# A change to a kernel

A Trainium2 kernel in raw Bass. Each change is traced through the code before it is run; then its result is given, and at the end why.

## The inputs

The reference program's inputs, by name, type and shape:

~~~text
L0_attn_x: float32 [4, 1024, 128]
L0_attn_W_in: float32 [256, 128]
L0_attn_W_state: float32 [128, 128]
L0_attn_W_dt: float32 [128, 128]
L0_attn_b_dt: float32 [128]
L0_attn_A_log: float32 [128]
L0_attn_W_C: float32 [128, 128]
L0_attn_D: float32 [128]
L0_attn_W_out: float32 [128, 128]
L0_ffn_gate_w: float32 [128, 8]
L0_ffn_gate_b: float32 [8]
L0_ffn_w1: float32 [8, 128, 512]
L0_ffn_b1: float32 [8, 512]
L0_ffn_w2: float32 [8, 512, 128]
L0_ffn_b2: float32 [8, 128]
L0_ffn_ln_g: float32 [128]
L0_ffn_ln_b: float32 [128]
L1_attn_xw: float32 [128]
L1_attn_rW: float32 [128, 128]
L1_attn_kW: float32 [128, 128]
L1_attn_vW: float32 [128, 128]
L1_attn_gW: float32 [128, 128]
L1_attn_r_la: float32 [64, 128]
L1_attn_r_lb: float32 [128, 64]
L1_attn_r_ll: float32 [128]
L1_attn_k_la: float32 [64, 128]
L1_attn_k_lb: float32 [128, 64]
L1_attn_k_ll: float32 [128]
L1_attn_v_la: float32 [64, 128]
L1_attn_v_lb: float32 [128, 64]
L1_attn_v_ll: float32 [128]
L1_attn_g_la: float32 [64, 128]
L1_attn_g_lb: float32 [128, 64]
L1_attn_g_ll: float32 [128]
L1_attn_d_la: float32 [64, 128]
L1_attn_d_lb: float32 [128, 64]
L1_attn_d_ll: float32 [128]
L1_attn_ln_w: float32 [8]
L1_attn_ln_b: float32 [8]
L1_attn_oW: float32 [128, 128]
L1_attn_init_state: float32 [16, 8, 8]
L1_attn_u: float32 [128]
L1_ffn_wg: float32 [8, 128]
L1_ffn_w1: float32 [8, 256, 128]
L1_ffn_w3: float32 [8, 256, 128]
L1_ffn_w2: float32 [8, 128, 256]
~~~

## The kernel

This version passes the check below. Parts that the changes do not touch are left out, as marked.

~~~python
from contextlib import ExitStack
import concourse.bass as bass
from concourse import mybir
F32 = mybir.dt.float32
F32R = mybir.dt.float32r
I32 = mybir.dt.int32
AX = mybir.AxisListType
ALU = mybir.AluOpType
ACT = mybir.ActivationFunctionType
P = 128
D = 128
NB, SEQ = 4, 1024
TOK = NB * SEQ
TILE = 512
SUB = TILE // P
NT = TOK // TILE
PAIRS = NT // 2
# ... lines 18 to 23 stand in the diff
TEMP = 0.9
# ... lines 25 to 27 left out
TOP = 2
GROUPS = TOK // P
PART_GROUPS = (8, 16, 8)
PARTS = len(PART_GROUPS)
MOST = max(PART_GROUPS)
GROUP0 = [sum(PART_GROUPS[:p]) for p in range(PARTS + 1)]
BODY = 4
UNROLL = 2
PART_TILES = [(g * P * TOP + E * (P - 1)) // P for g in PART_GROUPS]
PART_TILES[-1] += -sum(PART_TILES) % BODY
TILE0 = [sum(PART_TILES[:p]) for p in range(PARTS + 1)]
NTILES = TILE0[PARTS]
LO_ROW = 32
# ... lines 41 to 50 left out
LA = {"r": (0, 0), "k": (0, 1), "v": (1, 0), "g": (1, 1), "d": (2, 0)}
class Steps:
    def __init__(self, eng, sem, before, held=None):
        self.eng, self.sem, self.before, self.held, self.n = eng, sem, before, held, 0
    def step(self, ins):
        ins.then_inc(self.sem, 1)
        self.n += 1
    def settle(self):
        self.eng.wait_ge(self.sem, self.before + self.n)
    def settle_apart(self):
        self.settle()
        self.eng.sem_inc(self.held, 1)
class Layer:
# ... lines 64 to 66 left out
    def sb(self, name, shape, dt=F32):
        return self.ctx.enter_context(self.nc.sbuf_tensor(f"{self.name}_{name}", shape, dt))
    def bank(self, name):
        return self.ctx.enter_context(self.nc.psum_tensor(f"{self.name}_{name}", [P, TILE], F32))
    def sem(self, name):
        self.sems.append(self.nc.alloc_semaphore(name=f"{self.name}_{name}"))
        return self.sems[-1]
# ... lines 74 to 78 left out
def of_tile(x, t):
    return x[:, bass.ds(t * SUB, SUB), :]
def of_group(x, t, s):
    return x[:, bass.ds(t * SUB + s, 1), :].rearrange("p a d -> p (a d)")
# ... lines 83 to 91 stand in the diff
        raw_cols = raw_la[LORA:LORA + COLS, 2, :]
        banks = [L.bank(f"bank{k}") for k in range(8)]
# ... lines 94 to 106 stand in the diff
        squares = [(raw_sq[:, k, :], P, P) for k in range(len(SQUARES))]
        squares += [(raw_la[:, k, :] if k < 2 else raw_la[0:LORA + COLS, k, :], P if k < 2 else LORA + COLS, P) for k in range(3)]
        squares += [(raw_lb[:, k, :] if k < 2 else raw_lb[:, k, 0:LORA], P, P if k < 2 else LORA) for k in range(3)]
        outs = [res["sqT"][:, k, :] for k in range(len(SQUARES))]
# ... lines 111 to 118 stand in the diff
            def small(dst, src):
                sp.dma_start(dst, src).then_inc(small_in, 16)
# ... lines 121 to 128 stand in the diff
            small(res["before"][:, :], ins["const_before"])
            small(res["tile_start"][:, :], ins["const_tile_start"])
            small(res["gate_bias"][:, :], row(ins["L0_ffn_gate_b"]).broadcast_to([P, E]))
# ... lines 132 to 136 left out
            sp.wait_ge(ready, 1)
            sp.dma_start(slots_x.rearrange("(t p) d -> p t d", p=P), res["zeros"][:, :, :].broadcast_to([P, NTILES, D]))\
              .then_inc(later["slots_zeroed"], 16)
            for n, w in (("raw_s1", "L1_ffn_w1"), ("raw_s3", "L1_ffn_w3")):
                sp.dma_start(res[n][:, :, :], ins[w].rearrange("e (c p) h -> p (e c) h", p=P)).then_inc(later["swiglu_in"], 16)
            sp.dma_start(res["raw_s2"][:, :, :], ins["L1_ffn_w2"].rearrange("e h i -> h e i")).then_inc(later["swiglu_in"], 16)
            sp.wait_ge(x_in, 16)
        @block.gpsimd
        def _(pool):
            pool.memset(res["zeros"][:, :, :], 0.0)
            pool.memset(res["ones"][:, :], 1.0).then_inc(ready, 1)
            for n in VECTORS:
                pool.dma_start(raw_cols[COL[n]:COL[n] + 1, :], row(ins[n])).then_inc(vectors_in, 16)
            pool.dma_start(raw_cols[COL_WG:COL_WG + E, :], ins["L1_ffn_wg"]).then_inc(vectors_in, 16)
# ... lines 151 to 165 left out
            pool.tensor_tensor(res["head_centre"][:, :], ident[:, :], res["head_mean"][:, :], ALU.subtract).then_inc(misc, 1)
        @block.scalar
# ... lines 168 to 175 stand in the diff
                extra(raw_sq[:, 2 + k, :], ins[n])
            for q in LORAS:
                pair, half = LA[q]
# ... lines 179 to 187 stand in the diff
        @block.tensor
        def _(pe):
            pe.wait_ge(small_in, 16 * total_small)
            pe.wait_ge(vectors_in, 16 * (len(VECTORS) + 1))
            for k, (src, rows, cols) in enumerate(squares):
                if k >= 8:
                    pe.wait_ge(emptied, k - 7)
                pe.transpose(banks[k % 8][0:cols, 0:rows], src, ident[0:rows, 0:rows]).then_inc(turned, 1)
        @block.vector
        def _(dve):
# ... lines 198 to 213 stand in the diff
                                res["sqT"][:, SQ["vW"], :].rearrange("p (h j) -> p h j", j=HD)[:, :, j:j + 1]
                                .broadcast_to([P, HEADS, HD]))
def swiglu_weights(nc, res, ident, swiglu_in):
# ... lines 217 to 253 stand in the diff
        t1 = L.sb("t1", [P, 1])
        t2 = L.sb("t2", [P, 1])
        t3 = L.sb("t3", [P, 1])
# ... lines 257 to 261 left out
        def _(act):
# ... lines 263 to 266 left out
            act.activation(t3[:, :], t2[:, :], ACT.Ln, bias=1.0).then_inc(acted, 1)
# ... lines 268 to 270 left out
        def _(dve):
            dve.wait_ge(acted, 3)
# ... lines 273 to 279 stand in the diff
    QUADS = [g // SUB for g in PART_GROUPS]
# ... lines 281 to 289 stand in the diff
    base = res["e_temp"] if gelu else res["e_one"]
    with ExitStack() as ctx:
        L = Layer(nc, ctx, name)
# ... lines 293 to 296 left out
        G = object()
        lg, cut, first, mask, weight, gate = (each(n, G, E) for n in ("lg", "cut", "first", "mask", "weight", "gate"))
# ... lines 299 to 306 left out
        picked = each("picked", TOP, G, E)
# ... lines 308 to 333 stand in the diff
        var_ready, rstd_ready = L.sem("var_ready"), L.sem("rstd_ready")
        xn_ready = L.sem("xn_ready")
        xt_ps, xt_copied, xt_used = L.sem("xt_ps"), L.sem("xt_copied"), L.sem("xt_used")
        diff_ready, e2_ready = L.sem("diff_ready"), L.sem("e2_ready")
# ... lines 338 to 351 stand in the diff
        gates_ready = L.sem("gates_ready")
# ... lines 353 to 357 left out
        SENT = [16 * g * TOP for g in PART_GROUPS]
        group = lambda t, p: t[:, GROUP0[p]:GROUP0[p + 1]]
        def run(eng, body, beside, breaks=(), prepare=lambda i: None):
            i = 0
            while i < ITERS:
                n = i
                while n < ITERS - 1 and n > 0 and n not in beside and (n == i or n not in breaks):
# ... lines 365 to 410 stand in the diff
                n = QUAD0[p] + q
                pe.wait_ge(xn_ready, n + 1)
                if p == PARTS - 1:
# ... lines 414 to 417 left out
            def logits(p, q):
                n = QUAD0[p] + q
                pe.wait_ge(xt_copied, QUAD0[p + 1] if counts[p] is side else n + 1)
# ... lines 421 to 424 left out
            def count_tokens(p):
                pe.wait_ge(mask_ready, p + 1)
                chosen = mask[p][:, :, :].rearrange("p g e -> p (g e)")
                w = CW[p]
# ... lines 429 to 496 stand in the diff
                        turn_set(i * 2 + 2, 0, i + 1)
                    for part in beside.get(j, []):
# ... lines 499 to 510 stand in the diff
                    turn_tokens(p, q)
                    if q:
                        logits(p, q - 1)
# ... lines 514 to 519 stand in the diff
                           4: {0: at(logits, 2, 0) + at(logits, 2, 1), 3: at(count_tokens, 2)}},
# ... lines 521 to 541 stand in the diff
                for g in range(q * SUB, (q + 1) * SUB):
                    last = act.activation(back[p][0][:, g, :], back[p][0][:, g, :], ACT.Copy, scale=own[p][:, 0, g:g + 1])
                last.then_inc(lower_scaled, 1)
            def copy_tokens(p, q):
# ... lines 546 to 548 left out
                act.copy(xT[:, n % 2, :], early[p][q][:, :]).then_inc(xt_copied, 1)
            def body(i, first, last, beside, _ready):
# ... lines 551 to 578 stand in the diff
        def _(dve):
            ch = Steps(dve, chain, 0, held)
            def stats(p):
# ... lines 582 to 589 left out
                dve.tensor_scalar(group(ve, p), mv[:, GROUP0[p]:GROUP0[p + 1], 1], EPS, None, ALU.add).then_inc(var_ready, 1)
# ... lines 591 to 639 left out
            def places(p):
# ... lines 641 to 673 left out
                dve.tensor_scalar(index[p][:, :, :], place[p][:, :, :], -1.0, None, ALU.add).then_inc(index_ready, 1)
            def table(p):
# ... lines 676 to 680 left out
                tile_expert = expert[:, LAG + TILE0[p]:LAG + TILE0[p + 1]]
                ch.step(dve.tensor_reduce(tile_expert, ended[:, 0:tiles, :], AX.X, ALU.add))
# ... lines 683 to 688 stand in the diff
                for d in reversed(range(DIGITS - 1)):
                    to = packed[:, d % 2, lo:hi] if d else words[:, lo:hi]
                    ins = dve.scalar_tensor_tensor(to, so_far, float(E), digit(d), ALU.mult, ALU.add)
                    if d:
                        ch.step(ins)
                        ch.settle()
# ... lines 695 to 731 stand in the diff
                gs = range(q * SUB, (q + 1) * SUB)
# ... lines 733 to 740 left out
                if not gelu:
                    xt = x[:, GROUP0[p] + q * SUB:GROUP0[p] + (q + 1) * SUB, :]
                    dve.scalar_tensor_tensor(xt, y[0][:, wide, :], 0.5, xt, ALU.mult, ALU.add).then_inc(combined, 1)
            def norm(p, q):
# ... lines 745 to 757 left out
                dve.tensor_scalar(ve2[p][:, wide], mv2[p][:, wide, 1], EPS, None, ALU.add).then_inc(var2, 1)
            def finish(p, q):
# ... lines 760 to 769 left out
                ch.step(dve.tensor_tensor(y[0][:, wide, :], y[1][:, wide, :], res["post_g"][:, :].rearrange("p (a d) -> p a d", a=1)
                                          .broadcast_to([P, SUB, D]), ALU.mult))
                ch.settle()
                if q == 0:
# ... lines 774 to 787 stand in the diff
# ... lines 788 to 792 left out
# ... lines 793 to 799 stand in the diff
                            5: {2: at(places, 2), 3: at(table, 2)},
                            8: {1: at(gates, 0)},
                            9: {1: at(gates, 1)},
                            10: {1: at(gates, 2)},
                            13: {0: at(combine, 0, 0), 1: at(norm, 0, 0), 2: at(combine, 0, 1), 3: at(norm, 0, 1)},
                            14: {1: at(finish, 0, 0), 3: at(finish, 0, 1)},
# ... lines 806 to 813 stand in the diff
# ... lines 814 to 819 left out
        def _(pool):
# ... lines 821 to 826 left out
            def send(p):
                pool.wait_ge(index_ready, p + 1)
                for g in range(PART_GROUPS[p]):
                    for k in range(TOP):
                        pool.indirect_dma_start(slots_x[:, :], bass.IndirectOffsetOnAxis(index[p][:, k, g:g + 1], 0),
                                                xn[:, GROUP0[p] + g, :], None).then_inc(sent[p], 16)
# ... lines 833 to 836 left out
            def fetch(p, q):
                for g in range(q * SUB, (q + 1) * SUB):
                    for k in range(TOP):
                        pool.indirect_dma_start(back[p][k][:, g, :], None, slots_y[0:TILE0[p + 1] * P, :],
                                                bass.IndirectOffsetOnAxis(index[p][:, k, g:g + 1], 0)).then_inc(came[p][q], 16)
# ... lines 842 to 879 left out
def state_space(nc, x, res, ident):
# ... lines 881 to 883 left out
    with ExitStack() as ctx:
        L = Layer(nc, ctx, "ssm")
# ... lines 886 to 901 left out
        def _(pe):
# ... lines 903 to 927 left out
        def _(act):
# ... lines 929 to 950 left out
        def _(dve):
# ... lines 952 to 1014 left out
        def _(pool):
# ... lines 1016 to 1019 left out
def receptance(nc, x, res, ident, block_diag):
# ... lines 1021 to 1023 left out
    with ExitStack() as ctx:
        L = Layer(nc, ctx, "rwkv")
# ... lines 1026 to 1037 left out
        S = {}
# ... lines 1039 to 1050 left out
        def _(pe):
            with pe.Fori(0, STEPS_OF_TIME) as k:
# ... lines 1053 to 1065 left out
                def expand(n, p):
                    pair, half = LA[p]
# ... lines 1068 to 1125 left out
        def _(act):
# ... lines 1127 to 1172 left out
        def _(dve):
# ... lines 1174 to 1241 left out
                    dve.tensor_tensor(y[b], bank_b[b][:, :], v[b][:, :], ALU.add).then_inc(S["y_done"], 1)
# ... lines 1243 to 1258 left out
        def _(pool):
            with pool.Fori(0, STEPS_OF_TIME) as k:
# ... lines 1261 to 1263 left out
                for n, p in enumerate(LORAS):
                    for b in range(NB):
                        pool.wait_ge(S["scaled"], k * (NP * NB) + n * NB + b + 1)
                        pool.tensor_tensor(q[p][b][:, :], q[p][b][:, :], mid(b), ALU.add).then_inc(S["xin_ready"], 1)
                for j in range(HD):
                    n = k * (HD * NB) + j * NB
                    for b in range(NB):
# ... lines 1271 to 1273 left out
                        pool.tensor_tensor(T(b, 2), tw[b][:, j % 2, 0:TILE], q["r"][b][:, :], ALU.mult).then_inc(S["m_done"], 1)
def store(nc, x, out):
    with ExitStack() as ctx:
        stored = Layer(nc, ctx, "store").sem("stored")
        block = ctx.enter_context(nc.Block())
        @block.sync
        def _(sp):
            sp.dma_start(out.rearrange("b (g p) d -> p (b g) d", p=P), x[:, :, :]).then_inc(stored, 16)
            sp.wait_ge(stored, 16)
def build(nc, ins, out, layers=6):
    with ExitStack() as ctx:
        def sb(name, shape, dt=F32):
            return ctx.enter_context(nc.sbuf_tensor(name, shape, dt))
        x = sb("x", [P, NT * SUB, D])
        ident = sb("ident", [P, P])
        block_diag = sb("block_diag", [P, P])
        res = {}
        for n, shape in (("sqT", [P, len(SQUARES), P]), ("laT", [P, 3, P]), ("lbT", [P, 3, P]),
# ... lines 1292 to 1294 left out
                         ("gate0", [P, E]), ("before", [P, P]), ("ones", [P, P]), ("tile_start", [1, max(PART_TILES)]), ("zeros", [P, 1, D]),
# ... lines 1296 to 1322 stand in the diff
            if layers > 4:
                receptance(nc, x, res, ident, block_diag)
# ... lines 1325 to 1327 left out
_INS = ["L0_attn_x", "L0_attn_W_in", "L0_attn_W_state", "L0_attn_W_dt", "L0_attn_b_dt", "L0_attn_A_log", "L0_attn_W_C",
# ... lines 1329 to 1334 left out
def kernel(**inputs):
# ... lines 1336 to 1341 left out
    given = {n: _np.ascontiguousarray(inputs[n]) for n in _INS}
    given["const_ident"] = _np.eye(P, dtype=_np.float32)
# ... lines 1344 to 1349 stand in the diff
    out = nc.dram_tensor("out_x", (NB, SEQ, D), F32, kind="ExternalOutput").ap()
# ... lines 1351 to 1353 left out
~~~

## The check

Each version is built for the chip and then run in the instruction-level simulator with its race detector on. The run must end, and the outputs must be finite and agree with the reference within bounds. A version can fail by a data race, a semaphore race, a deadlock, NaN or inf, wrong values, a read of memory that it has not written, or a refusal by the build. The simulator fills memory that was never written with NaN and refuses most reads of bytes that still belong to an earlier tile.

## Change 1, to the kernel above

~~~diff
--- before.py
+++ after.py
@@ -18,6 +18,8 @@
 E = 8
 FF = 512
 FI = 256
+WIDE = FF + FF // P
+assert 2 * FI == FF
 HEADS, HD = 16, 8
 LORA = 64
 EPS = 1e-5
@@ -83,9 +85,7 @@
 def setup(nc, ins, x, res, ident, block_diag, slots_x, later):
     with ExitStack() as ctx:
         L = Layer(nc, ctx, "setup")
-        raw1 = L.sb("raw1", [P, E, FF])
-        raw2 = L.sb("raw2", [P, E * FF // P, D])
-        raw_bias = L.sb("raw_bias", [LO_ROW + 1, E * (FF + D)])
+        raw_bias = L.sb("raw_bias", [LO_ROW + 1, E * D])
         raw_sq = L.sb("raw_sq", [P, len(SQUARES), P])
         raw_la = L.sb("raw_la", [P, 3, P])
         raw_lb = L.sb("raw_lb", [P, 3, P])
@@ -94,13 +94,11 @@
         small_in = L.sem("small_in")
         vectors_in = L.sem("vectors_in")
         x_in = L.sem("x_in")
-        gelu_in = [L.sem("gelu_in1"), L.sem("gelu_in2")]
         bias_in = L.sem("bias_in")
         cleared = L.sem("cleared")
         ready = L.sem("ready")
         turned = L.sem("turned")
         emptied = L.sem("emptied")
-        high = L.sem("high")
         split = L.sem("split")
         misc = L.sem("misc")
         block = ctx.enter_context(nc.Block())
@@ -111,8 +109,6 @@
         outs += [res["laT"][:, k, :] if k < 2 else res["laT"][:, k, 0:LORA + COLS] for k in range(3)]
         outs += [res["lbT"][:, k, :] if k < 2 else res["lbT"][0:LORA, k, :] for k in range(3)]
         n_small = len(squares)
-        gelu_parts = [(raw1[:, :, :], res["w1h"][:, :, :], res["w1l"][:, :, :]),
-                      (raw2[:, :, :], res["w2"][:, :, 0, :], res["w2"][:, :, 1, :])]
         total_small = 8 + 2 + (len(SQUARES) - 1 + 2 * len(LORAS) + 1)
         @block.sync
         def _(sp):
@@ -121,8 +117,7 @@
             sp.dma_start(x[:, :, :], ins["L0_attn_x"].rearrange("b (g p) d -> p (b g) d", p=P)).then_inc(x_in, 16)
             sp.wait_ge(cleared, 1)
             for r in (0, LO_ROW):
-                sp.dma_start(raw_bias[r:r + 1, 0:E * FF], ins["L0_ffn_b1"].rearrange("(a e) f -> a (e f)", a=1)).then_inc(bias_in, 16)
-                sp.dma_start(raw_bias[r:r + 1, E * FF:], ins["L0_ffn_b2"].rearrange("(a e) f -> a (e f)", a=1)).then_inc(bias_in, 16)
+                sp.dma_start(raw_bias[r:r + 1, :], ins["L0_ffn_b2"].rearrange("(a e) f -> a (e f)", a=1)).then_inc(bias_in, 16)
             small(ident[:, :], ins["const_ident"])
             small(block_diag[:, :], ins["const_block"])
             small(res["gate0"][:, :], ins["L0_ffn_gate_w"])
@@ -168,8 +163,6 @@
         def _(act):
             def extra(dst, src):
                 act.dma_start(dst, src).then_inc(small_in, 16)
-            act.dma_start(raw1[:, :, :], ins["L0_ffn_w1"].rearrange("e d f -> d e f")).then_inc(gelu_in[0], 16)
-            act.dma_start(raw2[:, :, :], ins["L0_ffn_w2"].rearrange("e (c p) d -> p (e c) d", p=P)).then_inc(gelu_in[1], 16)
             extra(raw_sq[:, 0:2, :], ins["L0_attn_W_in"].rearrange("(a p) d -> p a d", p=P))
             for k, n in enumerate(("L0_attn_W_state", "L0_attn_W_dt", "L0_attn_W_C", "L0_attn_W_out", "L1_attn_rW",
                                    "L1_attn_kW", "L1_attn_vW", "L1_attn_gW", "L1_attn_oW")):
@@ -179,9 +172,9 @@
                 extra(raw_la[half * LORA:(half + 1) * LORA, pair, :], ins[f"L1_attn_{q}_la"])
                 extra(raw_lb[:, pair, half * LORA:(half + 1) * LORA], ins[f"L1_attn_{q}_lb"])
             extra(res["state0"][:, :], ins["L1_attn_init_state"].rearrange("h i j -> (h i) j"))
-            for k, (src, hi, _lo) in enumerate(gelu_parts):
-                act.wait_ge(gelu_in[k], 16)
-                act.copy(hi, src).then_inc(high, 1)
+            act.dma_start(res["w1"][:, :, 0:FF], ins["L0_ffn_w1"].rearrange("e d f -> d e f")).then_inc(later["gelu_in"], 16)
+            act.dma_start(res["w1"][:, :, FF:WIDE], ins["b1_columns"]).then_inc(later["gelu_in"], 16)
+            act.dma_start(res["w2"][:, :, :], ins["L0_ffn_w2"].rearrange("e (c p) d -> p (e c) d", p=P)).then_inc(later["gelu_in"], 16)
             for k, (dst, (src, rows, cols)) in enumerate(zip(outs, squares)):
                 act.wait_ge(turned, k + 1)
                 act.copy(dst, banks[k % 8][0:cols, 0:rows]).then_inc(emptied, 1)
@@ -198,16 +191,13 @@
             dve.memset(raw_bias[:, :], 0.0).then_inc(cleared, 1)
             dve.wait_ge(ready, 1)
             dve.tensor_copy(res["bias_ones"][:, :], res["ones"][0:LO_ROW + 1, :])
-            dve.wait_ge(bias_in, 64)
+            dve.wait_ge(bias_in, 32)
             lo = slice(LO_ROW, LO_ROW + 1)
             dve.tensor_copy(res["bias"][:, :], raw_bias[:, :]).then_inc(split, 1)
             dve.wait_ge(split, 1)
             dve.tensor_tensor(raw_bias[lo, :], raw_bias[lo, :], res["bias"][lo, :].bitcast(F32), ALU.subtract).then_inc(split, 1)
             dve.wait_ge(split, 2)
             dve.tensor_copy(res["bias"][lo, :], raw_bias[lo, :])
-            for k, (src, hi, lo) in enumerate(gelu_parts):
-                dve.wait_ge(high, k + 1)
-                dve.tensor_tensor(lo, src, hi.bitcast(F32), ALU.subtract)
             dve.wait_ge(emptied, n_small)
             for j in range(HD):
                 dve.tensor_copy(res["v_each"][:, j, :].rearrange("p (h i) -> p h i", i=HD),
@@ -217,37 +207,40 @@
     with ExitStack() as ctx:
         L = Layer(nc, ctx, "swiglu_weights")
         banks = [L.bank(f"bank{k}") for k in range(8)]
-        turned, emptied, high = L.sem("turned"), L.sem("emptied"), L.sem("high")
+        turned = L.sem("turned")
+        emptied = [L.sem("emptied_even"), L.sem("emptied_odd")]
         jobs = []
         for half, raw in enumerate(("raw_s1", "raw_s3")):
             for k in range(0, E * FI // P, 4):
                 e = slice(k * P // FI, (k + 4) * P // FI)
-                jobs.append(([res[raw][:, k + j, :] for j in range(4)], res["s13h"][:, e, half, :], res["s13l"][:, e, half, :]))
+                jobs.append(([res[raw][:, k + j, :] for j in range(4)], res["s13"][:, e, half * FI:(half + 1) * FI]))
         for k in range(0, E * FI // P, 4):
             jobs.append(([res["raw_s2"][:, (k + j) // 2, ((k + j) % 2) * P:((k + j) % 2 + 1) * P] for j in range(4)],
-                         res["s2"][:, k:k + 4, 0, :], res["s2"][:, k:k + 4, 1, :]))
+                         res["s2"][:, k:k + 4, :]))
         block = ctx.enter_context(nc.Block())
         def bank_as(k, like):
             return banks[k % 8][:, :].rearrange("p (c d) -> p c d", d=like.shape[-1])
         @block.tensor
         def _(pe):
             pe.wait_ge(swiglu_in, 48)
-            for k, (srcs, _hi, _lo) in enumerate(jobs):
+            for k, (srcs, _dst) in enumerate(jobs):
                 if k >= 8:
-                    pe.wait_ge(emptied, k - 7)
+                    pe.wait_ge(emptied[k % 2], (k - 8) // 2 + 1)
                 for j, src in enumerate(srcs):
                     last = pe.transpose(banks[k % 8][:, j * P:(j + 1) * P], src, ident[:, :])
                 last.then_inc(turned, 1)
         @block.scalar
         def _(act):
-            for k, (_src, hi, _lo) in enumerate(jobs):
+            for k in range(0, len(jobs), 2):
+                dst = jobs[k][1]
                 act.wait_ge(turned, k + 1)
-                act.copy(hi, bank_as(k, hi)).then_inc(high, 1)
+                act.copy(dst, bank_as(k, dst)).then_inc(emptied[0], 1)
         @block.vector
         def _(dve):
-            for k, (_src, hi, lo) in enumerate(jobs):
-                dve.wait_ge(high, k + 1)
-                dve.tensor_tensor(lo, bank_as(k, lo), hi.bitcast(F32), ALU.subtract).then_inc(emptied, 1)
+            for k in range(1, len(jobs), 2):
+                dst = jobs[k][1]
+                dve.wait_ge(turned, k + 1)
+                dve.tensor_copy(dst, bank_as(k, dst)).then_inc(emptied[1], 1)
 def rates(nc, res):
     with ExitStack() as ctx:
         L = Layer(nc, ctx, "rates")
@@ -273,7 +266,7 @@
             dve.scalar_tensor_tensor(t1[:, :], a_log, 0.0, t3[:, :], ALU.max, ALU.add).then_inc(summed, 1)
             dve.wait_ge(summed, 1)
             dve.tensor_scalar(res["neg_rate"][:, :], t1[:, :], RATE_EPS, -1.0, ALU.add, ALU.mult).then_inc(summed, 1)
-def mixture(nc, name, kind, x, res, ident, slots_x, slots_y, slots_zeroed=None):
+def mixture(nc, name, kind, x, res, ident, slots_x, slots_y, slots_zeroed=None, weights_in=None):
     gelu = kind == "gelu"
     F = FF if gelu else FI
     CH = F // P
@@ -281,9 +274,10 @@
     QUAD0 = [g // SUB for g in GROUP0]
     SET = BODY // 2
     ITERS = NTILES // BODY
-    TURN_LAG, LAG, RING = (1, 2, 2) if gelu else (2, 4, 4)
-    DIGITS = LAG + BODY
-    assert ITERS * BODY == NTILES and E ** DIGITS <= 2 ** 24
+    LAG, RING = (1, 2) if gelu else (2, 4)
+    BANKS = BODY
+    DIGITS = UNROLL * BODY
+    assert ITERS * BODY == NTILES and E ** DIGITS <= 2 ** 24 and LAG <= SET
     upto = lambda p: TILE0[p] // BODY
     ROUND = 1.5 * 2 ** 23
     gate_w = res["gate0"][:, :] if gelu else res["cols"][:, COL_WG:COL_WG + E]
@@ -308,26 +302,24 @@
         index = [L.sb(f"index{p}", [P, TOP, PART_GROUPS[p]], I32) for p in range(PARTS)]
         xT = L.sb("xT", [P, 2, TILE])
         ended = L.sb("ended", [1, max(PART_TILES), E])
-        expert = L.sb("expert", [1, LAG + NTILES])
+        expert = L.sb("expert", [1, LAG + NTILES + BODY])
+        expert_int = L.sb("expert_int", [1, NTILES], I32)
         packed = L.sb("packed", [1, 2, ITERS])
         words = L.sb("words", [1, ITERS], I32)
         xs = L.sb("xs", [P, BODY, D])
-        xTh = [L.sb(f"xTh{k}", [P, SET, P], F32R) for k in range(2)]
-        xTl = [L.sb(f"xTl{k}", [P, SET, P], F32R) for k in range(2)]
+        xsT = [L.sb(f"xsT{k}", [P, SET, P]) for k in range(2)]
+        weights = L.sb("weights", [P, BODY, WIDE if gelu else FF])
         hid = L.sb("hid", [P, RING, F])
-        sil = None if gelu else L.sb("sil", [P, 2, F])
-        hTh = L.sb("hTh", [P, RING, F], F32R)
-        hTl = L.sb("hTl", [P, RING, F], F32R)
+        sil = None if gelu else L.sb("sil", [P, BANKS, F])
         ys = [L.sb(f"ys{k}", [P, SET, D]) for k in range(2)]
         st2, mv2, ve2, rstd2 = each("st2", G, 6), each("mv2", G, 2), each("ve2", G), each("rstd2", G)
         back = [[xn[:, k * g:(k + 1) * g, :] for k in range(TOP)] for g in PART_GROUPS[:-1]]
         back.append([t[:, :, :].rearrange("p a b -> p (a b)").rearrange("p (g d) -> p g d", d=D) for t in (hid, xT)])
         turn = L.bank("turn")
-        hb = [L.bank(f"hb{k}") for k in range(2)]
-        tb = [L.bank(f"tb{k}") for k in range(2)]
+        hb = [L.bank(f"hb{k}") for k in range(BANKS)]
         ob = [L.bank(f"ob{k}") for k in range(2)]
         side = L.bank("side")
-        early = [hb, tb + [side, turn], [side, side]]
+        early = [hb[0:2], hb[2:4] + [side, turn], [side, side]]
         counts = [ob[0], ob[1], side]
         CW = [g * E for g in PART_GROUPS]
         chain, held = L.sem("dve_chain"), L.sem("held")
@@ -338,14 +330,13 @@
         mask_ready, counted = L.sem("mask_ready"), L.sem("counted")
         index_ready, table_ready = L.sem("index_ready"), L.sem("table_ready")
         sent = [L.sem(f"sent{p}") for p in range(PARTS)]
-        loaded = L.sem("loaded")
+        loaded = [L.sem(f"loaded{k}") for k in range(2)]
+        weights_ready = [L.sem(f"weights_ready{j}") for j in range(BODY)]
         turned = L.sem("turned")
-        xh_ready, split_done = L.sem("xh_ready"), L.sem("split_done")
+        set_ready = L.sem("set_ready")
         h_ready = L.sem("h_ready")
         sil_ready = L.sem("sil_ready")
         hid_ready = L.sem("hid_ready")
-        h_turned = L.sem("h_turned")
-        hh_ready, hl_ready = L.sem("hh_ready"), L.sem("hl_ready")
         out_ready, y_done = L.sem("out_ready"), L.sem("y_done")
         stored = [L.sem(f"stored{k}") for k in range(2)]
         came = [[L.sem(f"came{p}_{q}") for q in range(QUADS[p])] for p in range(PARTS)]
@@ -365,46 +356,72 @@
                     n += 1
                 if i in breaks:
                     breaks[i]()
-                times = (n - i) // UNROLL
-                if times > 1:
-                    with eng.Fori(0, times) as k:
-                        at = [k * UNROLL + (i + u) for u in range(UNROLL)]
-                        ready = [prepare(a) for a in at]
-                        for a, r in zip(at, ready):
-                            body(a, False, False, {}, r)
-                    i += times * UNROLL
+                turns = (n - i) // UNROLL
+                if turns > 1:
+                    with eng.Fori(0, turns) as k:
+                        ready = prepare(k * UNROLL + i)
+                        for u in range(UNROLL):
+                            body(k * UNROLL + (i + u), False, False, {}, (ready, u))
+                    i += turns * UNROLL
                 else:
-                    body(i, i == 0, i == ITERS - 1, beside.get(i, {}), prepare(i))
+                    body(i, i == 0, i == ITERS - 1, beside.get(i, {}), (prepare(i), 0))
                     i += 1
         @block.sync
         def _(sp):
-            BEHIND = LAG // SET
-            def load(i):
-                sp.dma_start(xs[:, :, :], slots_x[bass.ds(i * (BODY * P), BODY * P), :].rearrange("(j p) d -> p j d", p=P))\
-                  .then_inc(loaded, 16)
-            def store(k, odd, done):
-                sp.wait_ge(y_done, done)
+            SETS = NTILES // SET
+            w1 = res["w1" if gelu else "s13"]
+            def load(k, half):
+                sp.dma_start(xs[:, half * SET:(half + 1) * SET, :],
+                             slots_x[bass.ds(k * (SET * P), SET * P), :].rearrange("(j p) d -> p j d", p=P)).then_inc(loaded[half], 16)
+            def experts_of(i):
+                _, experts = nc.values_load_multi_w_load_instructions(
+                    expert_int[0:1, bass.ds(i * BODY, BODY)], engines=[mybir.EngineType.SP], min_val=0, max_val=E - 1)
+                return experts
+            def fill(j, e):
+                sp.dma_start(weights[:, j, :], w1[:, bass.ds(e, 1), :].rearrange("p a f -> p (a f)")).then_inc(weights_ready[j], 16)
+            def store(k, odd):
+                sp.wait_ge(y_done, k * SET + SET + 2)
                 sp.dma_start(slots_y[bass.ds(k * (SET * P), SET * P), :].rearrange("(j p) d -> p j d", p=P), ys[odd][:, :, :])\
                   .then_inc(stored[odd], 16)
-            def body(i):
-                sp.wait_ge(turned, i * 2 + 2)
-                load(i + 1)
-                for k in range(2):
-                    store(i * 2 + (k - BEHIND), (k - BEHIND) % 2, (i * 2 + (k - BEHIND + 1)) * SET + 2)
+            def body(i, first=False, load_odd=True, load_even=True, fills=True):
+                if load_odd:
+                    sp.wait_ge(turned, i * 2 + 2)
+                    load(i * 2 + 3, 1)
+                if fills:
+                    experts = experts_of(i + 1)
+                for j in range(BODY):
+                    if fills:
+                        sp.wait_ge(hid_ready, i * BODY + (j + 1 + BANKS))
+                        fill(j, experts[j])
+                    if j == 1 and not first:
+                        store(i * 2 - 1, 1)
+                    if j == 2 and load_even:
+                        sp.wait_ge(turned, i * 2 + 3)
+                        load(i * 2 + 4, 0)
+                store(i * 2, 0)
             sp.wait_ge(sent[0], SENT[0])
-            load(0)
-            sp.wait_ge(turned, 2)
-            load(1)
-            for k in range(2 - BEHIND):
-                store(k, k % 2, (k + 1) * SET + 2)
-            with sp.Fori(0, upto(1) - 2) as k:
-                body(k + 1)
-            for p in range(1, PARTS):
-                sp.wait_ge(sent[p], SENT[p])
-                with sp.Fori(0, upto(p + 1) - upto(p)) as k:
-                    body(k + (upto(p) - 1))
-            for k in range((ITERS - 1) * 2 - BEHIND, NTILES // SET):
-                store(k, k % 2, (k + 1) * SET + 2)
+            load(0, 0)
+            load(1, 1)
+            if weights_in:
+                sp.wait_ge(weights_in, 48)
+            sp.wait_ge(table_ready, 1)
+            for j, e in enumerate(experts_of(0)):
+                fill(j, e)
+            sp.wait_ge(turned, 1)
+            load(2, 0)
+            body(0, first=True)
+            i = 1
+            for p in range(1, PARTS + 1):
+                to = -(-(TILE0[p] - 2 * BODY - 1) // BODY) if p < PARTS else ITERS - 2
+                with sp.Fori(0, to - i) as k:
+                    body(k + i)
+                i = to
+                if p < PARTS:
+                    sp.wait_ge(sent[p], SENT[p])
+                    sp.wait_ge(table_ready, p + 1)
+            body(ITERS - 2, load_even=False)
+            body(ITERS - 1, load_odd=False, load_even=False, fills=False)
+            store(SETS - 1, 1)
         @block.tensor
         def _(pe):
             def turn_tokens(p, q):
@@ -429,68 +446,43 @@
                 pe.matmul(counts[p][:, w:2 * w], res["before"][:, :], chosen, start=True, stop=True)
                 pe.matmul(counts[p][:, 2 * w:3 * w], res["ones"][:, :], chosen, start=True, stop=True).then_inc(counted, 1)
             def turn_set(k, half, load):
-                pe.wait_ge(loaded, load * 16 + 16)
-                pe.wait_ge(split_done, k + 1)
+                pe.wait_ge(loaded[half], load * 16 + 16)
+                pe.wait_ge(set_ready, k + 1)
                 for j in range(SET):
                     last = pe.transpose(turn[:, j * P:(j + 1) * P], xs[:, half * SET + j, :], ident[:, :])
                 last.then_inc(turned, 1)
-            def first_products(s, j, k, e):
+            def first_products(s, j, i):
                 if j % SET == 0:
-                    pe.wait_ge(split_done, k + 2)
+                    pe.wait_ge(set_ready, i * 2 + (j // SET + 2))
+                pe.wait_ge(weights_ready[j], i * 16 + 16)
                 pe.wait_ge(hid_ready, s + 1)
-                xh, xl = (t[j // SET][:, j % SET, :] for t in (xTh, xTl))
-                o = hb[j % 2]
-                if gelu:
-                    flat = lambda w: w[:, bass.ds(e, 1), :].rearrange("p a f -> p (a f)")
-                    w1h, w1l = flat(res["w1h"]), flat(res["w1l"])
-                    pe.matmul(o[:, :], xh, w1h, start=True, stop=False)
-                    pe.matmul(o[:, :], xh, w1l, start=False, stop=False)
-                    pe.matmul(o[:, :], xl, w1h, start=False, stop=False)
-                    last = pe.matmul(o[:, :], res["bias_ones"][:, :], res["bias"][:, bass.ds(e * FF, FF)], start=False, stop=True)
-                else:
-                    wh, wl = (res[n][:, bass.ds(e, 1), :, :].rearrange("p a k f -> p (a k f)") for n in ("s13h", "s13l"))
-                    pe.matmul(o[:, :], xh, wh, start=True, stop=False)
-                    pe.matmul(o[:, :], xh, wl, start=False, stop=False)
-                    last = pe.matmul(o[:, :], xl, wh, start=False, stop=True)
+                for c in range(FF // P):
+                    last = pe.matmul(hb[j][:, c * P:(c + 1) * P], weights[:, j, c * P:(c + 1) * P], xsT[j // SET][:, j % SET, :],
+                                     start=True, stop=True)
                 last.then_inc(h_ready, 1)
-            def turn_hidden(s, j):
-                r, o = j % RING, tb[j % 2]
-                pe.wait_ge(hid_ready, s + 3)
-                pe.wait_ge(hl_ready, s + 1)
-                for c in range(CH):
-                    last = pe.transpose(o[:, c * P:(c + 1) * P], hid[:, r, c * P:(c + 1) * P], ident[:, :])
-                last.then_inc(h_turned, 1)
             def second_products(s, j, e):
-                pe.wait_ge(hl_ready, s + 3)
+                pe.wait_ge(hid_ready, s + (1 + BANKS))
                 pe.wait_ge(y_done, s + 1)
                 r, o = j % RING, ob[j % 2]
-                w2 = res["w2" if gelu else "s2"][:, :, :, :].rearrange("p (e c) h d -> p e c (h d)", e=E)
-                at = lambda c, n: w2[:, bass.ds(e, 1), c, 0:n].rearrange("p a d -> p (a d)")
-                cs = lambda c: slice(c * P, (c + 1) * P)
+                w2 = res["w2" if gelu else "s2"][:, :, :].rearrange("p (e c) d -> p e c d", e=E)
+                if gelu:
+                    pe.matmul(o[:, 0:D], res["bias_ones"][:, :], res["bias"][:, bass.ds(e * D, D)], start=True, stop=False)
                 for c in range(CH):
-                    if c:
-                        pe.matmul(o[:, D:2 * D], hTl[:, r, cs(c - 1)], at(c - 1, D),
-                                  start=False, stop=False)
-                    if c == CH - 1:
-                        pe.matmul(o[:, D:2 * D], hTl[:, r, cs(c)], at(c, D),
-                                  start=False, stop=False)
-                        if gelu:
-                            pe.matmul(o[:, 0:D], res["bias_ones"][:, :], res["bias"][:, bass.ds(e * D + E * FF, D)],
-                                      start=False, stop=False)
-                    last = pe.matmul(o[:, 0:2 * D], hTh[:, r, cs(c)], at(c, 2 * D),
-                                     start=c == 0, stop=c == CH - 1)
+                    last = pe.matmul(o[:, 0:D], hid[:, r, c * P:(c + 1) * P], w2[:, bass.ds(e, 1), c, :].rearrange("p a d -> p (a d)"),
+                                     start=not gelu and c == 0, stop=c == CH - 1)
                 last.then_inc(out_ready, 1)
             def word_of(i):
                 return pe.value_load(words[0:1, bass.ds(i, 1)], min_val=0, max_val=E ** DIGITS - 1)
-            def body(i, first, last, beside, word):
-                expert_of = lambda d: pe.snap((word >> (3 * d)) & (E - 1), min_val=0, max_val=E - 1)
+            def body(i, first, last, beside, ready):
+                word, u = ready
+                expert_of = lambda d: pe.snap((word >> (3 * (u * BODY + d))) & (E - 1), min_val=0, max_val=E - 1)
                 for j in range(BODY):
                     s = i * BODY + j
                     if j == 0:
                         turn_set(i * 2 + 1, 1, i)
-                    first_products(s, j, i * 2 + j // SET, expert_of(j + LAG))
-                    if not (first and j < TURN_LAG):
-                        turn_hidden(s - TURN_LAG, j - TURN_LAG)
+                    first_products(s, j, i)
+                    if first and j == LAG + 1:
+                        pe.wait_ge(table_ready, 2)
                     if not (first and j < LAG):
                         second_products(s - LAG, j - LAG, expert_of(j))
                     if j == 2 and not last:
@@ -499,12 +491,9 @@
                         part()
                 if last:
                     for d in range(LAG):
-                        if d < TURN_LAG:
-                            turn_hidden(NTILES - TURN_LAG + d, BODY - TURN_LAG + d)
                         second_products(NTILES - LAG + d, BODY - LAG + d, expert_of(BODY + d))
             pe.sem_inc(xt_used, 2)
             pe.sem_inc(h_ready, 2 * SET)
-            pe.sem_inc(h_turned, RING)
             pe.sem_inc(out_ready, RING)
             for p in range(PARTS - 1):
                 for q in range(QUADS[p]):
@@ -514,6 +503,8 @@
                 logits(p, QUADS[p] - 1)
                 count_tokens(p)
             pe.wait_ge(table_ready, 1)
+            if weights_in:
+                pe.wait_ge(weights_in, 48)
             turn_set(0, 0, 0)
             at = lambda f, *a: [lambda: f(*a)]
             run(pe, body, {3: {2: at(turn_tokens, 2, 0), 3: at(turn_tokens, 2, 1)},
@@ -521,21 +512,20 @@
                 {upto(p): (lambda p=p: pe.wait_ge(table_ready, p + 1)) for p in range(1, PARTS)}, word_of)
         @block.scalar
         def _(act):
-            def high_tokens(k, half):
+            def copy_set(k, half):
                 act.wait_ge(turned, k + 1)
                 act.wait_ge(h_ready, k * SET + SET)
-                act.copy(xTh[half][:, :, :], turn[:, 0:SET * P].rearrange("p (j d) -> p j d", j=SET)).then_inc(xh_ready, 1)
+                act.copy(xsT[half][:, :, :], turn[:, 0:SET * P].rearrange("p (j d) -> p j d", j=SET)).then_inc(set_ready, 1)
             def nonlinear(s, j):
                 act.wait_ge(h_ready, s + 1 + 2 * SET)
                 if gelu:
-                    act.wait_ge(h_turned, s + 1)
-                    act.activation(hid[:, j % RING, :], hb[j % 2][:, :], ACT.Gelu).then_inc(hid_ready, 1)
+                    act.wait_ge(out_ready, s + 1)
+                    for c in range(CH):
+                        last = act.activation(hid[:, j % RING, c * P:(c + 1) * P], hb[j][:, c * P:(c + 1) * P], ACT.Gelu,
+                                              bias=weights[:, j, FF + c:FF + c + 1])
+                    last.then_inc(hid_ready, 1)
                 else:
-                    act.activation(sil[:, j % 2, :], hb[j % 2][:, 0:FI], ACT.Silu).then_inc(sil_ready, 1)
-            def high_hidden(s, j):
-                act.wait_ge(h_turned, s + 1 + RING)
-                act.wait_ge(out_ready, s + 1)
-                act.copy(hTh[:, j % RING, :], tb[j % 2][:, 0:F]).then_inc(hh_ready, 1)
+                    act.activation(sil[:, j, :], hb[j][:, 0:FI], ACT.Silu).then_inc(sil_ready, 1)
             def scale_lower(p, q):
                 act.wait_ge(gates_ready, p + 1)
                 act.wait_ge(came[p][q], 16 * SUB * TOP)
@@ -551,28 +541,24 @@
                 for j in range(BODY):
                     s = i * BODY + j
                     if j == 0:
-                        high_tokens(i * 2 + 1, 1)
+                        copy_set(i * 2 + 1, 1)
                     nonlinear(s, j)
-                    if not (first and j < TURN_LAG):
-                        high_hidden(s - TURN_LAG, j - TURN_LAG)
                     if j == 2 and not last:
-                        high_tokens(i * 2 + 2, 0)
+                        copy_set(i * 2 + 2, 0)
                     for part in beside.get(j, []):
                         part()
+            act.sem_inc(set_ready, 1)
             if gelu:
-                act.sem_inc(hid_ready, 2)
+                act.sem_inc(hid_ready, BANKS)
             for p in range(PARTS - 1):
                 for q in range(QUADS[p]):
                     copy_tokens(p, q)
             nc.scalar.preload_act_table(ACT.Gelu if gelu else ACT.Silu)
-            high_tokens(0, 0)
+            copy_set(0, 0)
             at = lambda f, *a: [lambda: f(*a)]
             run(act, body, {3: {2: at(copy_tokens, 2, 0), 3: at(copy_tokens, 2, 1)},
                             12: {3: at(scale_lower, 0, 0)}, 13: {1: at(scale_lower, 0, 1)},
                             19: {3: at(scale_lower, 1, 0)}, 20: {1: at(scale_lower, 1, 1)}})
-            for d in range(LAG):
-                if d < TURN_LAG:
-                    high_hidden(NTILES - TURN_LAG + d, BODY - TURN_LAG + d)
             for p, q in ((1, 2), (1, 3), (2, 0), (2, 1)):
                 scale_lower(p, q)
         @block.vector
@@ -683,6 +669,7 @@
                 ch.settle()
                 ch.step(dve.tensor_scalar(tile_expert, tile_expert, float(E - 1), None, ALU.min))
                 ch.settle()
+                ch.step(dve.tensor_copy(expert_int[:, TILE0[p]:TILE0[p + 1]], tile_expert))
                 lo, hi = upto(p), upto(p + 1)
                 digit = lambda d: expert[:, lo * BODY + d:(hi - 1) * BODY + d + 1:BODY]
                 so_far = digit(DIGITS - 1)
@@ -695,37 +682,22 @@
                     else:
                         ins.then_inc(table_ready, 1)
                     so_far = to
-            def low_tokens(k, half):
-                dve.wait_ge(xh_ready, k + 1)
-                dve.tensor_tensor(xTl[half][:, :, :], turn[:, 0:SET * P].rearrange("p (j d) -> p j d", j=SET),
-                                  xTh[half][:, :, :].bitcast(F32), ALU.subtract).then_inc(split_done, 1)
             def multiply(s, j):
                 dve.wait_ge(sil_ready, s + 1)
-                dve.wait_ge(h_turned, s + 1)
-                dve.tensor_tensor(hid[:, j % RING, :], sil[:, j % 2, :], hb[j % 2][:, FI:2 * FI], ALU.mult).then_inc(hid_ready, 1)
-            def low_hidden(s, j):
-                r = j % RING
-                dve.wait_ge(hh_ready, s + 1)
-                dve.tensor_tensor(hTl[:, r, :], tb[j % 2][:, 0:F], hTh[:, r, :].bitcast(F32), ALU.subtract).then_inc(hl_ready, 1)
+                dve.wait_ge(out_ready, s + 1)
+                dve.tensor_tensor(hid[:, j % RING, :], sil[:, j, :], hb[j][:, FI:2 * FI], ALU.mult).then_inc(hid_ready, 1)
             def output(s, j, kk):
                 dve.wait_ge(out_ready, s + 1 + RING)
                 if j % SET == 0:
                     dve.wait_ge(stored[j // SET], kk * 16 + 16)
-                dve.tensor_reduce(ys[j // SET][:, j % SET, :], ob[j % 2][:, 0:2 * D].rearrange("p (a d) -> p d a", a=2), AX.X, ALU.add)\
-                   .then_inc(y_done, 1)
+                dve.tensor_copy(ys[j // SET][:, j % SET, :], ob[j % 2][:, 0:D]).then_inc(y_done, 1)
             def body(i, first, last, beside, _ready):
                 for j in range(BODY):
                     s = i * BODY + j
-                    if j == 0:
-                        low_tokens(i * 2 + 1, 1)
                     if not gelu:
                         multiply(s, j)
-                    if not (first and j < TURN_LAG):
-                        low_hidden(s - TURN_LAG, j - TURN_LAG)
                     if not (first and j < LAG):
                         output(s - LAG, (j - LAG) % BODY, i if j >= LAG else i - 1)
-                    if j == 2 and not last:
-                        low_tokens(i * 2 + 2, 0)
                     for part in beside.get(j, []):
                         part()
             def combine(p, q):
@@ -774,14 +746,12 @@
                     dve.wait_ge(shifted, p + 1)
                 xt = x[:, GROUP0[p] + q * SUB:GROUP0[p] + (q + 1) * SUB, :]
                 dve.tensor_tensor(xt, xt, y[0][:, wide, :], ALU.add).then_inc(combined, 1)
-            dve.sem_inc(split_done, 1)
-            dve.sem_inc(hl_ready, 2)
             dve.sem_inc(y_done, 2)
             for k in range(2):
                 dve.sem_inc(stored[k], 16)
             if not gelu:
-                dve.sem_inc(hid_ready, 2)
-            dve.memset(expert[:, 0:LAG], 0.0)
+                dve.sem_inc(hid_ready, BANKS)
+            dve.memset(expert[:, :], 0.0)
             stats(0)
             normalise(0)
             stats(1)
@@ -793,7 +763,6 @@
             route(1)
             places(1)
             table(1)
-            low_tokens(0, 0)
             at = lambda f, *a: [lambda: f(*a)]
             run(dve, body, {3: {0: at(normalise, 2)},
                             4: {2: at(route, 2)},
@@ -806,8 +775,6 @@
                             20: {0: at(combine, 1, 0), 1: at(norm, 1, 0), 2: at(combine, 1, 1), 3: at(norm, 1, 1)},
                             21: {1: at(finish, 1, 0), 3: at(finish, 1, 1)}})
             for d in range(LAG):
-                if d < TURN_LAG:
-                    low_hidden(NTILES - TURN_LAG + d, BODY - TURN_LAG + d)
                 output(NTILES - LAG + d, BODY - LAG + d, ITERS - 1)
             quads = [(1, 2), (1, 3), (2, 0), (2, 1)]
             for n, (p, q) in enumerate(quads):
@@ -1296,27 +1263,26 @@
                          ("post_g", [P, D]), ("post_b", [P, D])):
             res[n] = sb(n, shape)
         res["cols"] = res["laT"][:, 2, LORA:LORA + COLS]
-        later = {n: nc.alloc_semaphore(name=n) for n in ("slots_zeroed", "swiglu_in")}
+        later = {n: nc.alloc_semaphore(name=n) for n in ("slots_zeroed", "swiglu_in", "gelu_in")}
         slots_x = nc.dram_tensor("slots_x", (NTILES * P, D), F32).ap()
         slots_y = nc.dram_tensor("slots_y", (NTILES * P, D), F32).ap()
         with ExitStack() as raw:
             for n, shape in (("raw_s1", [P, E * FI // P, D]), ("raw_s3", [P, E * FI // P, D]), ("raw_s2", [P, E, FI])):
                 res[n] = raw.enter_context(nc.sbuf_tensor(n, shape, F32))
             with ExitStack() as first:
-                for n, shape in (("w1h", [P, E, FF]), ("w1l", [P, E, FF]), ("w2", [P, E * FF // P, 2, D]),
-                                 ("bias", [LO_ROW + 1, E * (FF + D)]), ("bias_ones", [LO_ROW + 1, P])):
-                    res[n] = first.enter_context(nc.sbuf_tensor(n, shape, F32R))
+                for n, shape, dt in (("w1", [P, E, WIDE], F32), ("w2", [P, E * FF // P, D], F32),
+                                     ("bias", [LO_ROW + 1, E * D], F32R), ("bias_ones", [LO_ROW + 1, P], F32R)):
+                    res[n] = first.enter_context(nc.sbuf_tensor(n, shape, dt))
                 setup(nc, ins, x, res, ident, block_diag, slots_x, later)
                 rates(nc, res)
                 if layers > 0:
-                    mixture(nc, "gelu0", "gelu", x, res, ident, slots_x, slots_y, later["slots_zeroed"])
+                    mixture(nc, "gelu0", "gelu", x, res, ident, slots_x, slots_y, later["slots_zeroed"], later["gelu_in"])
                 if layers > 1:
                     state_space(nc, x, res, ident)
                 if layers > 2:
                     mixture(nc, "gelu1", "gelu", x, res, ident, slots_x, slots_y)
-            for n in ("s13h", "s13l"):
-                res[n] = raw.enter_context(nc.sbuf_tensor(n, [P, E, 2, FI], F32R))
-            res["s2"] = raw.enter_context(nc.sbuf_tensor("s2", [P, E * FI // P, 2, D], F32R))
+            for n, shape in (("s13", [P, E, FF]), ("s2", [P, E * FI // P, D])):
+                res[n] = raw.enter_context(nc.sbuf_tensor(n, shape, F32))
             if layers > 3:
                 swiglu_weights(nc, res, ident, later["swiglu_in"])
                 mixture(nc, "swiglu0", "swiglu", x, res, ident, slots_x, slots_y)
@@ -1344,6 +1310,7 @@
     given["const_block"] = _np.kron(_np.eye(HEADS, dtype=_np.float32), _np.ones((HD, HD), _np.float32))
     given["const_before"] = _np.triu(_np.ones((P, P), _np.float32), 1)
     given["const_tile_start"] = (P * _np.arange(max(PART_TILES), dtype=_np.float32)).reshape(1, -1)
+    given["b1_columns"] = _np.ascontiguousarray(given.pop("L0_ffn_b1").reshape(E, FF // P, P).transpose(2, 0, 1))
     for n, a in given.items():
         arrays[f"in_{n}"] = a
         aps[n] = nc.dram_tensor(f"in_{n}", a.shape, _mybir.dt.from_np(a.dtype), kind="ExternalInput").ap()
~~~

### Trace

1. Hunks in order.
- Constants: `WIDE` = 516, with an assert that 2·FI equals FF.
- setup: `raw1`, `raw2`, `gelu_in`, `high` and the weights' hi/lo split go. `raw_bias` shrinks to E·D and its wait becomes `bias_in` 32. Three ACT DMAs fill `w1` and `w2` on `later["gelu_in"]`.
- swiglu_weights: jobs have one destination; `emptied` is split in two (ACT even jobs, DVE odd).
- mixture constants: LAG 1/2, RING 2/4, BANKS 4, DIGITS 8.
- mixture buffers: `expert` longer, new `expert_int`, `xsT`, `weights`; `sil` has 4 slots; banks are turn, 4 hb, 2 ob, side.
- semaphores: `loaded` per half, `weights_ready[4]`, `set_ready`; `xh_ready`, `split_done`, `h_turned`, `hh_ready`, `hl_ready` go.
- `run`: one word per two trips.
- SP program rewritten; PE, ACT and DVE bodies rewritten.
- build and kernel: new `res` shapes, `b1_columns`.

2. Sizes. PART_TILES is 2g+7: 23, 39, 23, the last padded to 26. TILE0 = 0, 23, 62, 88; ITERS = 22; `upto` = 0, 5, 15, 22; SETS = 44. E**8 = 2^24, so the assert holds and the largest word, 2^24−1, is exact in fp32. PSUM is 1+4+2+1 = 8 banks. SBUF shrinks: `w1h`, `w1l` and `w2` were 64 KiB per partition and are now about 32; `hTh`, `hTl`, `raw1`, `raw2` leave, and `weights` adds about 8 KiB.

3. setup. `bias_in` now gets two DMAs, 32, matching the wait. `small_in` counts do not change. Removed waits on `high` guarded only the removed splits. The three DMAs give 48; SP and PE both wait `weights_in` 48 in gelu0 before reading `w1`/`w2`. gelu1 passes none, but it follows gelu0, which has already waited. `b1_columns` is reshape(E,4,P).transpose(2,0,1), so [128,8,4], fitting `w1[:, :, 512:516]`.

4. Orientation. `matmul(hb, weights chunk, xsT)` gives lhsT.T @ rhs = [f, tokens]. The gelu bias is then per partition f: column FF+c holds b1[e, c·128+p], right. `hid` chunk c as lhsT has K = f, M = tokens; `w2[:, e, c, :]` is [f, D]; the output is [tokens, D]. For swiglu, columns 0:FI are w1 and FI: are w3, filled by jobs with `half * FI`; `s2` chunk k+j is the transpose of expert (k+j)//2, half (k+j)%2. All agree.

5. PSUM flags. Four start=True matmuls in one hb bank: does one clear another's sum? The Trainium skill's PSUM page says the flag clears bits of the bank, not data; each chunk is one closed group on its own columns, so nothing is lost. In `ob`, gelu's bias matmul has start=True and the rest start=False on the same columns. swiglu starts at c == 0.

6. Token path. `turn_set(k)` waits `set_ready` k+1: primed 1 plus sets 0..k−1 copied. `copy_set(k)` waits `h_ready` 2k+2: primed 4 plus tiles through set k−2, so `xsT[half]` is free. `first_products` waits `set_ready` 2i+j//2+2, its own set copied. Loads: `load(2i+3)` waits `turned` 2i+2, and `load(2i+4)` waits 2i+3, each the previous user of that half. PE waits `loaded[half]` 16·(load+1), with one load in flight per semaphore.

7. Weights. `fill(j)` in SP body i waits `hid_ready` 4i+j+5: primed 4, so tile 4i+j is through its nonlinearity. For gelu that follows ACT's bias read and, by `h_ready`, PE's read. For swiglu DVE's multiply implies the same. PE then waits `weights_ready[j]` 16(i+1), i+1 fills. ACT's bias read is ordered through `h_ready`.

8. Rings. `hb[j]`: `hid_ready` s+1 means tile s−4 consumed. `hid`: `out_ready` s+1, primed RING, means tile s−RING's second product is done. `ob`: `y_done` s+1, primed 2, means tile s−2. `sil[j]`: ACT's write follows first product s, which followed multiply s−4. `ys`: `stored` 16·kk+16 is the prior trip's store. Each closes.

9. Early phase. DVE's removed `low_tokens(0, 0)` used to order PE's main loop behind `table(1)`. Can PE now overwrite `ob[1]` (counts[1]) while DVE reads it? Second product of tile 0 at j = LAG writes `ob[0]`, covered by `table_ready` 1; tile 1 at j = LAG+1 writes `ob[1]`, and `if first and j == LAG + 1: pe.wait_ge(table_ready, 2)` stands before it. The hb banks as `early`: tile 0 waits `set_ready` 2, from `copy_set(0, 0)`, after ACT's `copy_tokens`. `turn` as early[1][3]: the last `logits(1, 3)` waits `xt_copied` n+1, covering its copy. Those lines close it.

10. Words. Digit d of word i is expert[4i+d], and tile t sits at LAG+t; body uses digit 4u+j for tile 4i+j−LAG, right. Tail: digits 4+d give index 88+d. Highest read index is 84+7 = 91, and the size is 93 or 94. Word 14 in part 1 reads index 63 (tile 62, gelu) before it is computed; the full `memset` makes it zero, and 14 is only trip u=1 of the pair starting at 13, since 5..14 is five pairs and a break stands at 15. So digits 4..7 of word 14 are never used. The memset and later writes share DVE's strict FIFO, with settles on later instructions in between.

11. `expert_int`. It is written after a settle, stepped, and settled before `table_ready` rises. SP: bodies 1..3 use experts up to trip 4 (tiles 16–19) and loads up to set 10 (tiles 20, 21), all under 23. It waits `sent[1]` and `table_ready` 2, then bodies 4..13 reach tiles 59 and set 30 (60, 61), under 62. Then 14..19, body 20 loads set 43 and fills trip 21; body 21 does neither. Stores run 0..43 once each. No index escapes.

12. Deadlock. SP body i needs PE's turn at j=0, then hid tiles 4i.. in order; `store(2i-1)` needs outputs to 4i−1, from DVE's j = LAG−1; `store(2i)` needs 4i+1, by j = LAG+1. No later fill is needed for these. `sent[1]` depends on places(1), before the loop; `sent[2]` on DVE body 5, and SP wants it at 14. `route(2)` at DVE body 4, j=2 follows multiply(18), so PE reaches `count_tokens`. ACT's `copy_set(2i+2)` at j=2 needs `turned` 2i+3, which PE issues after a second product requiring only tiles ACT has already finished.

13. swiglu_weights: 12 jobs; k = 8..11 wait `emptied[0]`≥1, `emptied[1]`≥1, then 2, 2: jobs 0..3. ACT and DVE work in different banks.

14. Pool's final waits and the logits destination are left out; store counts per parity are unchanged, so nothing printed breaks them. Whether the builder takes four register loads on SP per trip cannot be settled from these lines.

15. No fault is found. The riskiest new access is `second_products` writing `ob[1]` without DVE's old split ordering, closed by the `table_ready` 2 wait; next is the reuse of `weights[:, j, :]`, closed by `hid_ready` 4i+j+5. The forecast is a pass, with residual doubt on the unseen builder calls.

Verdict before the run: it passes the check (chance of passing: 82 in 100).

### Result

The version passed the check.

## Why change 1 passed

A near version failed with a data race:

~~~text
PsumBankConflict: PSUM bank conflict (core 0): PE WRITE(gelu0_ob1) and the earlier DVE READ(gelu0_ob1) both use PSUM bank 6, partitions 0-31, and nothing orders them: the earlier instruction is DVE instruction #200 and engine PE is only synchronized with DVE instructions through #190.
[cut]
~~~

From that version to this one:

~~~diff
--- before.py
+++ after.py
@@ -482,4 +482,6 @@
                         turn_set(i * 2 + 1, 1, i)
                     first_products(s, j, i)
+                    if first and j == LAG + 1:
+                        pe.wait_ge(table_ready, 2)
                     if not (first and j < LAG):
                         second_products(s - LAG, j - LAG, expert_of(j))
~~~

The place most likely to break is the reuse of `ob[1]`. It first serves as `counts[1]`, which DVE reads while placing part 1. It then takes the second product of tile 1.

Before the change, `low_tokens(0, 0)` stood after `table(1)` on DVE, and PE's first product waited on `split_done`, so PE could not get there early. The change removes DVE's half of the token split, so ACT's copy alone now raises `set_ready`. In the gelu layers `hid_ready` also comes from ACT, and `y_done` is primed by 2, which already meets tile 1's wait of `s + 1`. None of these waits covers DVE's part 1 work.

The added lines supply that order. With LAG 1, `if first and j == LAG + 1` holds at j = 2, directly before tile 1's product, and `pe.wait_ge(table_ready, 2)` puts it behind `table(1)`.

The near version lacks exactly these two lines. Its message names a PE write and a DVE read of `gelu0_ob1`, with PE synchronized through #190 and the read at #200. The pair is likely tile 1's product and a `counts[1]` read in `places(1)`, whose reading lines are left out.

The deciding rule, in the message and on the PSUM page, is that two engines' accesses to one bank and quadrant must be ordered. In swiglu, DVE's `multiply` raises `hid_ready`, which gives that order anyway.

On a chip. No chip run of this version is shown, and a pass in the simulator leaves that open.

The trace in hindsight. The forecast was right. Step 9 decided it: it saw that the removed `low_tokens(0, 0)` had ordered PE and named the `table_ready` 2 wait that replaces it.

One false step. Step 12 says "requiring only tiles ACT has already finished"; `second_products` also has `pe.wait_ge(y_done, s + 1)`, which needs DVE's outputs of earlier tiles, and in swiglu `hid_ready` is raised by DVE. Neither closes a cycle. The same step's `multiply(18)` holds in swiglu alone, since DVE's `body` calls `multiply` under `if not gelu:`.

Step 14 left open the builder's handling of four expert values on SP; the pass settles that it builds and runs in the simulator. It also rested on left-out lines for Pool's last waits and the logits destination.

To carry over. When a change removes or moves to another engine a step whose semaphore also ordered a reused PSUM bank, list the bank's earlier readers and check that a remaining wait covers them, not counting primed increments.
